# A change to a kernel

A Trainium2 kernel in raw Bass. Each change is traced through the code before it is run; then its result is given, and at the end why.

## The inputs

From the reference program:

~~~python
kernel_name = 'mk_flamingo_gated_d2_seqx_r8_09ebe9'
~~~

The reference program's inputs, by name, type and shape:

~~~text
x: float32 [2, 512, 128]
ctx_1024: float32 [2, 77, 128]
mask_Bx1xSxS2_ik1: int32 [2, 1, 512, 77]
g_xattn: float32 [2]
g_ffn: float32 [2]
L0_xattn_Wq: float32 [128, 128]
L0_xattn_bq: float32 [128]
L0_xattn_Wk: float32 [128, 128]
L0_xattn_bk: float32 [128]
L0_xattn_Wv: float32 [128, 128]
L0_xattn_bv: float32 [128]
L0_xattn_Wo: float32 [128, 128]
L0_xattn_bo: float32 [128]
L0_ffn_router_w: float32 [128, 8]
L0_ffn_w1: float32 [8, 128, 512]
L0_ffn_b1: float32 [8, 512]
L0_ffn_w2: float32 [8, 512, 128]
L0_ffn_b2: float32 [8, 128]
L0_ffn_sw1: float32 [128, 512]
L0_ffn_sb1: float32 [512]
L0_ffn_sw2: float32 [512, 128]
L0_ffn_sb2: float32 [128]
L1_xattn_Wv: float32 [128, 128]
L1_xattn_Wk: float32 [128, 128]
L1_xattn_Wq: float32 [128, 128]
L1_xattn_Wo: float32 [128, 128]
L1_xattn_bo: float32 [128]
L1_ffn_router_prob: float32 [4, 256, 4]
L1_ffn_norm_w: float32 [128]
L1_ffn_norm_b: float32 [128]
L1_ffn_q_w: float32 [128, 128]
L1_ffn_q_b: float32 [128]
L1_ffn_k_w: float32 [128, 128]
L1_ffn_k_b: float32 [128]
L1_ffn_v_w: float32 [128, 128]
L1_ffn_v_b: float32 [128]
L1_ffn_o_w: float32 [128, 128]
L1_ffn_o_b: float32 [128]
~~~

## The kernel

This version passes the check below. Parts that the changes do not touch are left out, as marked.

~~~python
from contextlib import ExitStack
import numpy as np
import concourse.bass as bass
from concourse import mybir
F32 = mybir.dt.float32
BF16 = mybir.dt.bfloat16
I32 = mybir.dt.int32
U16 = mybir.dt.uint16
F16 = mybir.dt.float16
ALU = mybir.AluOpType
ACT = mybir.ActivationFunctionType
AX = mybir.AxisListType
P = 128
B = 2
S = 512
D = 128
NT = B * S // P
TB = S // P
# ... lines 19 to 21 left out
E = 8
# ... lines 23 to 27 left out
NTOK = B * S
# ... lines 29 to 40 left out
D_MAX = {"A": [(1, 0), (1, 1), (1, 2)], "B": [(0, h) for h in range(4)],
# ... lines 42 to 46 left out
O_AT = [[(0, 0)], [(1, 0), (4, 3 * P)], [(2, 0), (5, 2 * P), (6, 3 * P)], [(3, 0), (7, 2 * P)]]
COLS = ["bqA", "bkA", "bqD", "bkD", "nw", "nb", "zero"] + [f"hm{i}" for i in range(4)] + ["hd0", "hd1"] + \
    [f"sb1_{c}" for c in range(FC)] + [f"b1_{k}" for k in range(E * FC)]
COL = {name: i for i, name in enumerate(COLS)}
# ... lines 51 to 70 left out
IN_TILES = [range(5 * (e // 2), 5 * (e // 2) + 3) if e % 2 == 0 else range(5 * (e // 2) + 3, 5 * (e // 2) + 5) for e in range(E)]
# ... lines 72 to 78 left out
WKB = 4
WARM_X = {("A", 0): 6, ("A", 1): 0, ("B", 0): 0, ("B", 1): 6, ("C", 0): 66, ("C", 1): 0, ("D", 0): 0, ("D", 1): 0}
def bank_jobs():
    jobs = []
    def add(who, *names):
        jobs.extend((name, who) for name in names)
    def mx(L, b, lo, hi):
        add("dve", *[("mx", L, b, n) for n in range(lo, hi)])
    def mxd(b, g):
        add("dve", *[("mxd", b, g, i) for i in range(len(D_MAX[g]))])
# ... lines 89 to 91 left out
    def first_unit_a():
# ... lines 93 to 100 left out
        add("dve", ("tm", "A", 0, 1))
    def first_unit_c():
        add("pe", ("fill", "C", 0))
        mx("C", 1, 0, 16)
        add("act", ("pv", "C", 0, 0))
        add("dve", ("nT", "C", 1))
        add("act", ("pv", "C", 0, 1))
        add("dve", ("tm", "C", 0, 0))
        add("pe", ("fill", "C", 1))
        add("dve", ("tm", "C", 0, 1))
# ... lines 111 to 114 left out
    add("act", ("xT", "A", 0))
    add("dve", ("some", 1), ("q", "A", 0))
    mx4("A")
    add("act", ("xT", "A", 1), ("v", "A"))
    add("dve", ("nT", "A", 0), ("q", "A", 1))
# ... lines 120 to 122 left out
    add("act", ("onT", "A", 0), ("pv", "A", 1, 0))
    add("dve", ("y", "A", 0), ("tm", "A", 1, 0))
    add("act", ("v", "C"), ("pv", "A", 1, 1))
    add("dve", ("tm", "A", 1, 1))
    add("act", ("onT", "A", 1), ("xT", "B", 0))
    add("dve", ("y", "A", 1), ("logits", 0))
    add("act", ("xT", "B", 1))
    add("dve", ("logits", 1), ("pos", 0), ("pos", 1), ("sh", 0), ("sh", 1))
    add("pe", ("fill", "B", 0))
    add("act", ("xg", 0), ("xg", 1))
    for e in range(E):
        if e + 2 < E:
            add("act", ("xg", e + 2))
        add("dve", *[("eo", i) for i in OUT_TILES[e]])
    add("act", ("xTh", "C", 0), ("xTh", "C", 1))
    mx4("C")
    add("act", ("xT", "C", 1))
    add("dve", ("nT", "C", 0))
    add("act", ("q", "C", 1))
# ... lines 142 to 167 stand in the diff
    add("act", ("h4", 1))
    add("dve", ("tm", "D", 0))
    wk_round("D", 1)
    add("act", ("pv", "D", 1))
    add("dve", ("onT", "D", 0), ("y", "D", 0), ("tm", "D", 1))
    add("act", ("onT", "D", 1))
    add("dve", ("y", "D", 1))
    return jobs
JOBS = bank_jobs()
# ... lines 177 to 183 stand in the diff
def build(nc, a, out):
    with ExitStack() as ctx:
        def sb(name, shape, dt=F32):
            return ctx.enter_context(nc.sbuf_tensor(name, shape, dt))
        def sem(name):
            return ctx.enter_context(nc.semaphore(name))
        def dram(name, shape, dt):
            return nc.dram_tensor(name, shape, dt, kind="Internal").ap()
        ts = ctx.enter_context(nc.psum_tensor("ts", [P, 4, 512], F32))
        wk = ctx.enter_context(nc.psum_tensor("wk", [P, WKB, 512], F32))
# ... lines 194 to 196 left out
        xT = sb("xT", [P, NTOK])
# ... lines 198 to 213 left out
        qT = [sb(f"qT{b}", [P, S]) for b in range(B)]
        kblk = {L: sb(f"kblk{L}", [P, B, 4, NK]) for L in "AC"}
        vst = {L: sb(f"vst{L}", [NK, 2 * B, 2, 4, 32]) for L in "AC"}
        hb = sb("hb", [P, 4])
        hbd = sb("hbd", [P, 2])
        tg = sb("tg", [P, 4])
        tgs = sb("tgs", [P, 1])
        bias = sb("bias", [P, 4, D])
# ... lines 222 to 240 left out
        fill = sb("fill", [P, D])
        kd = w1[:, :, :].rearrange("p e f -> p (e f)")[:, 0:B * 2 * S].rearrange("p (b v n) -> p b v n", b=B, v=2)
# ... lines 243 to 256 left out
        def col(name):
            at = PACK_AT["cols"][0] + COL[name]
            return pk[:, at:at + 1]
# ... lines 260 to 266 left out
        at, to = BPACK_AT["token"]
        token = bpk[:, at:to].bitcast(F16).rearrange("p (c t) -> p c t", c=2)
# ... lines 269 to 289 left out
        xs_d = dram("xs_d", [ROWS, D], F32)
        y_d = dram("y_d", [ROWS, D], F32)
        x_in = [sem(f"x_in{b}") for b in range(B)]
        mask_in, maskn_in, vrow_in = sem("mask_in"), sem("maskn_in"), sem("vrow_in")
        pk_in = [sem(f"pk_in{i}") for i in range(3)]
        bpk_in = [sem(f"bpk_in{i}") for i in range(2)]
        moe_in = [sem(f"moe_in{i}") for i in range(3)]
# ... lines 297 to 302 stand in the diff
        pol = sem("pool_chain")
        hb_ready, tg_ready, tgs_ready, bias_ready = sem("hb_ready"), sem("tg_ready"), sem("tgs_ready"), sem("bias_ready")
        mneg_ready, mnegn_ready = sem("mneg_ready"), sem("mnegn_ready")
        var_ready, rstd_ready, xn_ready, xb_ready = sem("var_ready"), sem("rstd_ready"), sem("xn_ready"), sem("xb_ready")
        job_mm, job_dve, job_act = sem("job_mm"), sem("job_dve"), sem("job_act")
        nsp_ready = sem("nsp_ready")
        s_mm, s_exp = sem("s_mm"), sem("s_exp")
        pv1_mm = sem("pv1_mm")
        x_moe = sem("x_moe")
        ex_ready, hot_ready, at_ready, dst_ready = (sem(n) for n in ("ex_ready", "hot_ready", "at_ready", "dst_ready"))
        slot_ready = sem("slot_ready")
        qh_mm, qh_act = sem("qh_mm"), sem("qh_act")
        hid_mm, hid_act = sem("hid_mm"), sem("hid_act")
        fill_src, fill_y, xs_out = (sem(n) for n in ("fill_src", "fill_y", "xs_out"))
        rows_mm, rows_ready = sem("rows_mm"), sem("rows_ready")
        xg_in = [sem(f"xg_in{e}") for e in range(E)]
        y_in = [sem(f"y_in{i}") for i in range(len(Y_PARTS))]
        y_scats = [sem(f"y_scat{i}") for i in range(OB)]
        out_sem, xg_first = sem("out_sem"), sem("xg_first")
        def done(*name):
            who, value = taken(JOB[name])
            return (job_dve if who == "dve" else job_act), value
        TS_ROUNDS = [(L, b, r) for L, b in UNITS for r in range(4) if WK_ROUNDS.get((L, b)) != r]
        def s_index(L, b, r):
            return TS_ROUNDS.index((L, b, r))
        def exps_done(L, b, r):
            if WK_ROUNDS.get((L, b)) == r:
                return done("s", L, b, 3)
            return s_exp, 2 * (s_index(L, b, r) + 1)
        block = ctx.enter_context(nc.Block())
        @block.sync
        def _(sp):
# ... lines 335 to 355 left out
            sp.dma_start(y_d[:, :].rearrange("(c t p) d -> p (c t) d", p=P, t=NT),
                         fill[:, :].unsqueeze(1).broadcast_to([P, 2 * NT, D])).then_inc(fill_y, 16)
# ... lines 358 to 368 left out
            for b in range(B):
                sp.wait_ge(*done("y", "D", b))
# ... lines 371 to 373 left out
        def _(pool):
# ... lines 375 to 388 left out
            def shift_rstd(L, b):
                own(pool.tensor_scalar(shift[:, :], mv[:, b, :, 0], -1.0, None, ALU.mult))
                pool.wait_ge(rstd_ready, LN[L, b] + 1)
                pool.tensor_tensor(shift[:, :], shift[:, :], rstd[:, b, 0, :], ALU.mult).then_inc(shift_ready, 1)
# ... lines 393 to 396 left out
            pool.tensor_scalar(nspA[:, :, 0:NK], maskn, 0.0, -1.0, ALU.is_equal, ALU.mult).then_inc(mnegn_ready, 1)
# ... lines 398 to 401 left out
            pool.memset(fill[:, :], 0.0).then_inc(fill_src, 1)
# ... lines 403 to 408 left out
            for name, (i, gate) in BIAS.items():
                pool.tensor_scalar(bias[:, i, :], pack(name), gate, None, ALU.mult).then_inc(bias_ready, 1)
# ... lines 411 to 429 left out
            def scatter(i):
                pool.wait_ge(*done("eo", i))
# ... lines 432 to 452 left out
            pool.wait_ge(job_mm, JOB["eo", ST - 1] + 1)
# ... lines 454 to 469 left out
        def _(pe):
            seen = [0]
            def bank(*name):
# ... lines 473 to 475 left out
                if n >= WKB:
                    who, value = taken(n - WKB)
                    if who != "pe":
                        pe.wait_ge(job_dve if who == "dve" else job_act, value)
# ... lines 480 to 484 left out
            def fill(L, b, n):
                keep_warm(bank("fill", L, b), n).then_inc(job_mm, 1)
            def after(*name):
                pe.wait_ge(*done(*name))
            def columns(L, b):
                return xTD[:, b, :] if L == "D" else xT[:, S * b:S * b + S]
            def transposes_x(L, b):
                w = bank("xT", L, b)
                keep_warm(w, WARM_X[L, b])
                for t in range(TB):
                    pe.wait_ge(xn_ready, TB * LN[L, b] + t + 1)
                    m = pe.transpose(w[:, P * t:P * t + P], xn[:, TB * b + t, :], ident)
                m.then_inc(job_mm, 1)
            def project(name, L, b, wait_products=0):
                w = bank(name, L, b)
                keep_warm(w, wait_products)
                after("xT", L, b)
                if name == "v":
                    for t in range(TB):
                        m = pe.matmul(w[:, P * t:P * t + P], columns(L, b)[:, P * t:P * t + P], pack("wvD"), start=True, stop=True)
                else:
                    m = pe.matmul(w, pack(f"w{name}{L}"), columns(L, b), start=True, stop=True)
                m.then_inc(job_mm, 1)
            def columns_and_queries_c():
                for h in range(2):
# ... lines 510 to 515 left out
                    m.then_inc(job_mm, 1)
# ... lines 517 to 521 left out
            def context_keys(L):
                w = bank("k", L)
                pe.matmul(w[:, 0:B * NK], pack(f"wk{L}"), ctxT, start=True, stop=True).then_inc(job_mm, 1)
            def context_values(L):
# ... lines 526 to 531 left out
                m.then_inc(job_mm, 1)
            def any_kept(b):
                w = bank("some", b)
                pe.wait_ge(mneg_ready, b + 1)
                pe.matmul(w, onesb[0:NK, :], mnegT[:, S * b:S * b + S], start=True, stop=True).then_inc(job_mm, 1)
            def maxima4(L, t):
                if t % 2 == 0:
                    first = JOB["mx4", L, t, 0]
                    banks = {(first + i) % WKB: bank("mx4", L, t, i) for i in range(4)}
                else:
                    banks = {j: ts[:, j, :] for j in range(4)}
                    if t == 3:
                        pe.wait_ge(mx4_out, 1 if L == "A" else 3)
                if L == "C":
                    if t >= 2:
                        keep_warm(banks[0], 1)
                    pe.wait_ge(qh_act, min(t, 1) + 1)
                if t == 0:
                    if L == "A":
                        keep_warm(banks[0], 3)
                        after("q", "A", 0)
                    after("k", L)
                if L == "A":
                    for j in range(4):
                        pe.matmul(banks[j][:, 0:4 * NK], mnegT[:, P * t:P * t + P], bpack("big4")[0:NK, :],
                                  start=True, stop=False, skip_group_check=True)
                for j in range(4):
                    m = pe.matmul(banks[j][:, 0:4 * NK], qT[0][32 * j:32 * j + 32, P * t:P * t + P],
                                  kblk[L][32 * j:32 * j + 32, 0, :, :].rearrange("p i k -> p (i k)"),
                                  start=(L == "C"), stop=True, skip_group_check=True)
                if t % 2 == 0:
                    m.then_inc(job_mm, 4)
                else:
                    m.then_inc(mx4_mm, 1)
            def maxima_a(lo, hi):
# ... lines 567 to 569 left out
                for n0 in range(lo, hi, 2):
                    banks = {n: bank("mx", "A", 1, n) for n in (n0, n0 + 1)}
                    for n, w in banks.items():
# ... lines 573 to 575 left out
                    for n, w in banks.items():
                        t, j = n // 4, n % 4
                        pe.matmul(w[:, 0:4 * NK], qT[1][32 * j:32 * j + 32, P * t:P * t + P],
                                  kblk["A"][32 * j:32 * j + 32, 1, :, :].rearrange("p i k -> p (i k)"),
                                  start=False, stop=True, skip_group_check=True).then_inc(job_mm, 1)
            def maxima_c(lo, hi):
                if lo == 0:
                    after("q", "C", 1)
                banks = {n: bank("mx", "C", 1, n) for n in range(lo, hi)}
                for n, w in banks.items():
                    t, j = n // 4, n % 4
                    pe.matmul(w[:, 0:4 * NK], qT[1][32 * j:32 * j + 32, P * t:P * t + P],
# ... lines 588 to 613 stand in the diff
                w = w.bitcast(BF16)
                pe.wait_ge(nsp_ready, UNIT[L, b] + 1)
                rows = MASKED_ROWS if L == "A" else P
                if L == "A":
                    pe.wait_ge(mnegn_ready, 1)
                for t in range(TB):
                    src = nspA[:, TB * b + t, 0:rows] if L == "A" else nsp[:, t, :]
                    m = pe.transpose(w[0:rows, P * t:P * t + P], src, identb)
                m.then_inc(job_mm, 1)
            def score_banks(L, b, r):
                if WK_ROUNDS.get((L, b)) == r:
                    return [bank("s", L, b, j) for j in range(4)], job_mm, 2
                n = s_index(L, b, r)
                if n > 0:
                    pe.wait_ge(s_exp, 2 * n)
                return [ts[:, j, :] for j in range(4)], s_mm, 1
            def scores(L, b, r):
                banks, full, count = score_banks(L, b, r)
                if r == 0:
                    after("nT", L, b)
                if L == "D":
                    for j in range(4):
                        for i, (h, at) in enumerate(D_BANKS[j]):
                            pe.matmul(banks[j][:, at:at + NQ[h]], kd[32 * j:32 * j + 32, b, h // 4, P * r:P * r + P],
                                      qT[b][32 * j:32 * j + 32, 0:NQ[h]], start=(i == 0), stop=False, skip_group_check=True)
                    for j in range(4):
                        for h, at in D_BANKS[j]:
                            m = pe.matmul(banks[j][:, at:at + NQ[h]], selD[32 * j:32 * j + 32, h // 4, :],
                                          nsT[b][32 * j:32 * j + 32, 0:NQ[h]], start=False, stop=True, skip_group_check=True)
                        if j % 2 == 1:
                            m.then_inc(full, count)
                    return
                for j in range(4):
                    pe.matmul(banks[j][0:NK, :], kblk[L][32 * j:32 * j + 32, b, r, :], qT[b][32 * j:32 * j + 32, :], start=True, stop=False)
                for j in range(4):
                    if L == "A":
                        m = pe.matmul(banks[j][0:NK, :], selA[0:MASKED_ROWS, 4 * j + r, :], nsT[b][0:MASKED_ROWS, :], start=False, stop=True)
                    else:
                        m = pe.matmul(banks[j][0:NK, :], selC[32 * j:32 * j + 32, r, :], nsT[b][32 * j:32 * j + 32, :], start=False, stop=True)
                    if j % 2 == 1:
                        m.then_inc(full, count)
            def scores_h4(b):
# ... lines 656 to 660 left out
                pe.matmul(w.rearrange("p (k q) -> p k q", k=TB), selD[0:32, 1, :], nsT[b][0:32, 0:P].unsqueeze(1).broadcast_to([32, TB, P]),
                          start=False, stop=True, skip_group_check=True).then_inc(job_mm, 1)
            def values(L, b, k):
# ... lines 664 to 671 left out
                m.then_inc(job_mm, 1)
            def values_d(w, b, kt):
                pe.wait_ge(*exps_done("D", b, kt))
                if kt == 0:
                    after("v", "D", b)
                    after("h4", b)
                p2 = pr[UNIT["D", b] % 2]
                for i in range(3):
                    for j in range(4):
                        if i < len(O_AT[j]):
                            h, at = O_AT[j][i]
                            src = P2H4 + P * kt if h == 4 else D_WIDTH * kt + P2AT[h]
                            m = pe.matmul(w[32 * j:32 * j + 32, at:at + NQ[h]], vst2[:, b, kt, h, :], p2[:, src:src + NQ[h]],
                                          start=(kt == 0 and i == 0), stop=(kt == TB - 1), skip_group_check=True)
                return m
            def token_major(L, b, k, wait_products=0):
# ... lines 688 to 692 left out
                m.then_inc(job_mm, 1)
            def channel_major(L, b, wait_products=0):
# ... lines 695 to 699 left out
                m.then_inc(job_mm, 1)
            def project_out(L, b, wait_products=0):
# ... lines 702 to 706 left out
                m.then_inc(job_mm, 1)
            def token_major_d(b, wait_products=0):
# ... lines 709 to 714 left out
                m.then_inc(job_mm, 1)
            def channel_major_d(b, wait_products=0):
# ... lines 717 to 722 left out
                m.then_inc(job_mm, 1)
            def project_out_d(b, wait_products=0):
# ... lines 725 to 730 left out
                m.then_inc(job_mm, 1)
            def logits(b):
# ... lines 733 to 738 left out
                m.then_inc(job_mm, 1)
            def positions(c, wait_products):
# ... lines 741 to 751 left out
                m.then_inc(job_mm, 1)
            def hidden(n, lhs, rhs, width):
                if n >= 4:
                    pe.wait_ge(hid_act, n - 3)
                elif n == 0:
                    pe.wait_ge(s_exp, 2 * (s_index("A", 1, 3) + 1))
                pe.matmul(ts[:, n % 4, 0:width], lhs, rhs, start=True, stop=True).then_inc(hid_mm, 1)
# ... lines 759 to 761 left out
            def shared_out(b, lo=0, hi=TB):
# ... lines 763 to 770 left out
                if hi == TB:
                    m.then_inc(job_mm, 1)
# ... lines 773 to 780 left out
            def gathered(e):
# ... lines 782 to 785 left out
                m.then_inc(job_mm, 1)
# ... lines 787 to 792 left out
            def expert_out(i):
# ... lines 794 to 802 left out
                m.then_inc(job_mm, 1)
# ... lines 804 to 881 left out
            fill("B", 0, 5)
# ... lines 883 to 897 left out
            transposes_max("C", 0, 2)
            project("q", "C", 1)
            first_unit_c()
            scores("C", 1, 0)
            channel_major("C", 0)
            project_out("C", 0, 3)
            scores("C", 1, 1)
# ... lines 905 to 950 stand in the diff
            scores("D", 1, 0)
            scores("D", 1, 1)
            scores("D", 1, 2)
            w = bank("pv", "D", 1)
            values_d(w, 1, 0).then_inc(job_mm, 1)
            channel_major_d(0)
            values_d(w, 1, 1)
            project_out_d(0)
            scores("D", 1, 3)
            values_d(w, 1, 2)
            values_d(w, 1, 3).then_inc(pv1_mm, 1)
# ... lines 962 to 965 left out
        def _(act):
            def job(*name):
                n = JOB[name]
                act.wait_ge(job_mm, n + 1)
                return wk[:, n % WKB, :]
            def copy_out(dst, *name):
                act.activation(dst, job(*name), ACT.Copy).then_inc(job_act, 1)
            def take_xT(L, b):
                copy_out(xT[:, S * b:S * b + S], "xT", L, b)
            def normalize(L, b):
                act.wait_ge(rstd_ready, LN[L, b] + 1)
                act.wait_ge(shift_ready, "ABC".index(L) + 1)
                for t in range(TB):
                    act.activation(xn[:, TB * b + t, :], x[:, TB * b + t, :], ACT.Identity, scale=rstd[:, b, 0, t:t + 1],
                                   bias=shift[:, t:t + 1]).then_inc(xn_ready, 1)
            def take_context_keys(L):
                w = job("k", L)[:, 0:B * NK].rearrange("p (b k) -> p b k", b=B)
                if L == "A":
                    act.wait_ge(hb_ready, 1)
                for i in range(4):
                    m = act.activation(kblk[L][:, :, i, :], w, ACT.Identity, scale=col(f"hm{i}"),
                                       bias=hb[:, i:i + 1] if L == "A" else col("zero"))
                m.then_inc(job_act, 1)
            def take_context_values(L):
# ... lines 990 to 993 left out
                m.then_inc(job_act, 1)
            def exps(L, b, r):
                u = UNIT[L, b] % 2
                for i in range(2):
                    if WK_ROUNDS.get((L, b)) == r:
                        n = JOB["s", L, b, 2 * i]
                        act.wait_ge(job_mm, n + 2)
                        src, out_of, count = wk[:, n % WKB:n % WKB + 2, :], job_act, 2
                    else:
                        act.wait_ge(s_mm, 2 * s_index(L, b, r) + i + 1)
                        src, out_of, count = ts[:, 2 * i:2 * i + 2, :], s_exp, 1
                    if L != "D":
                        m = act.activation(prs[u][0:NK, r, 2 * i:2 * i + 2, :], src[0:NK], ACT.Exp)
                    elif i == 0:
                        m = act.activation(pr[u][:, D_WIDTH * r:D_WIDTH * r + 1024].rearrange("p (c n) -> p c n", c=2), src, ACT.Exp)
                    else:
                        m = act.activation(pr[u][:, D_WIDTH * r + 1024:D_WIDTH * r + D_WIDTH].rearrange("p (c n) -> p c n", c=2),
                                           src[:, :, 0:384], ACT.Exp)
                    m.then_inc(out_of, count)
            def exp_h4(b):
                act.activation(pr[UNIT["D", b] % 2][:, P2H4:P2H4 + S], job("h4", b), ACT.Exp).then_inc(job_act, 1)
# ... lines 1015 to 1029 left out
                exps("A", 0, 0)
                exps("A", 0, 1)
                exps("A", 0, 2)
                copy_out(oT[0][:, 0, :], "pv", "A", 0, 0)
                exps("A", 0, 3)
                copy_out(oT[0][:, 1, :], "pv", "A", 0, 1)
            first_unit_a()
            exps("A", 1, 0)
            exps("A", 1, 1)
            exps("A", 1, 2)
            copy_out(onT[0][:, :], "onT", "A", 0)
            copy_out(oT[1][:, 0, :], "pv", "A", 1, 0)
            exps("A", 1, 3)
            take_context_values("C")
            copy_out(oT[1][:, 1, :], "pv", "A", 1, 1)
            act.wait_ge(*done("y", "A", 0))
# ... lines 1046 to 1048 left out
            act.wait_ge(*done("logits", 0))
            act.activation(gates[:, 0:TB, :], lg[:, 0:TB, :], ACT.Exp).then_inc(ex_ready, 1)
            take_xT("B", 1)
            act.wait_ge(*done("logits", 1))
            act.activation(gates[:, TB:NT, :], lg[:, TB:NT, :], ACT.Exp).then_inc(ex_ready, 1)
            for n in range(2 * FC):
                b, c = n // FC, n % FC
                act.wait_ge(hid_mm, n + 1)
                act.activation(hs[:, c, S * b:S * b + S], ts[:, n % 4, :], ACT.Silu, bias=col(f"sb1_{c}")).then_inc(hid_act, 1)
            for e in range(E):
                n = P * len(IN_TILES[e])
                at = P * IN_TILES[e][0]
                act.activation(xgT[:, at:at + n], job("xg", e)[:, 0:n], ACT.Copy).then_inc(job_act, 1)
                if e >= 3:
                    last = 5 * ((e - 3) // 2) + (2 if (e - 3) % 2 == 0 else 4)
                    act.wait_ge(job_mm, JOB["eo", last] + 1)
                for c in range(FC):
                    n = 2 * FC + FC * e + c
                    act.wait_ge(hid_mm, n + 1)
                    act.activation(he[:, e % 3, c, :], ts[:, n % 4, 0:CAP], ACT.Silu, bias=col(f"b1_{FC * e + c}")).then_inc(hid_act, 1)
            act.activation(table[:, :], col("zero"), ACT.Exp)
            for h in range(2):
                act.activation(xT[:, 2 * P * h:2 * P * h + 2 * P], job("xTh", "C", h)[:, 0:2 * P], ACT.Copy).then_inc(job_act, 1)
            for h in range(2):
                act.wait_ge(qh_mm, h + 1)
                act.activation(qT[0][:, 2 * P * h:2 * P * h + 2 * P], ts[:, 2 + h, 0:2 * P], ACT.Copy).then_inc(qh_act, 1)
            act.wait_ge(x_moe, 2)
            normalize("C", 1)
            take_xT("C", 1)
            copy_out(qT[1][:, :], "q", "C", 1)
            for r in range(4):
                exps("C", 0, r)
            copy_out(oT[0][:, 0, :], "pv", "C", 0, 0)
            copy_out(oT[0][:, 1, :], "pv", "C", 0, 1)
            for r in range(4):
# ... lines 1084 to 1099 stand in the diff
                exps("D", 1, r)
            act.wait_ge(pv1_mm, 1)
            w = job("pv", "D", 1)
            act.activation(oT[1][:, 0, 0:3 * P], w[:, 0:3 * P], ACT.Copy)
            act.activation(oT[1][0:96, 0, 3 * P:4 * P], w[0:96, 3 * P:4 * P], ACT.Copy).then_inc(job_act, 1)
            w = job("onT", "D", 1)
            for e in range(TB):
                n = D >> e
                m = act.activation(onT[1][0:n, P * e:P * e + P], w[0:n, P * e:P * e + P], ACT.Copy)
            m.then_inc(job_act, 1)
        @block.vector
        def _(v):
# ... lines 1112 to 1116 left out
            def job(*name):
                n = JOB[name]
                v.wait_ge(job_mm, n + 1)
                return wk[:, n % WKB, :]
            def norm_stats(L, b):
                for t in range(TB):
                    m = v.bn_stats(stats[:, t, :], x[:, TB * b + t, :])
                own(m)
                for t in range(TB):
                    m = v.bn_aggr(mv[:, b, t, :], stats[:, t, :])
                own(m)
                if L == "D":
                    v.tensor_scalar(ve[:, b, 1, :], mv[:, b, :, 1], 1.0 + EPS, EPS * EPS, ALU.mult, ALU.add)
                v.tensor_scalar(ve[:, b, 0, :], mv[:, b, :, 1], EPS, None, ALU.add).then_inc(var_ready, 1)
            def norm(L, b):
                v.wait_ge(rstd_ready, LN[L, b] + 1)
                for t in range(TB):
                    v.tensor_scalar(xn[:, TB * b + t, :], x[:, TB * b + t, :], mv[:, b, t, 0:1],
                                    rstd[:, b, 1 if L == "D" else 0, t:t + 1], ALU.subtract, ALU.mult).then_inc(xn_ready, 1)
            def take_maxima(L, b, lo, hi):
                for n in range(lo, hi):
                    t, j = n // 4, n % 4
# ... lines 1139 to 1161 stand in the diff
                    v.wait_ge(job_mm, JOB["mx", "C", 1, n + 1] + 1)
                    at = JOB["mx", "C", 1, n] % WKB
                    v.tensor_reduce(nmx[:, t, 4 * j:4 * j + 8].rearrange("p (j i) -> p j i", j=2),
                                    wk[:, at:at + 2, 0:4 * NK].rearrange("p j (i k) -> p j i k", k=NK),
                                    AX.X, ALU.max, negate=True).then_inc(job_dve, 2)
            def take_maxima4(L, t):
                if t % 2 == 0:
                    v.wait_ge(job_mm, JOB["mx4", L, t, 3] + 1)
                else:
                    v.wait_ge(mx4_mm, t // 2 + (1 if L == "A" else 3))
                m = v.tensor_reduce(nmx[:, t, :].rearrange("p (j i) -> p j i", j=4),
                                    (wk if t % 2 == 0 else ts)[:, :, 0:4 * NK].rearrange("p j (i k) -> p j i k", k=NK),
                                    AX.X, ALU.max, negate=True)
                if t % 2 == 0:
                    m.then_inc(job_dve, 4)
                else:
# ... lines 1178 to 1185 stand in the diff
                    v.wait_ge(*done("mx", L, b, H - 1))
                if L == "A":
                    src, rest = nmx[:, :, :], nmr[:, :, :]
                    dst = [nspA[:, TB * b:TB * b + TB, NK + H * s:NK + H * s + H] for s in range(3)]
                else:
                    k = 2 if L == "D" else 4
                    src, rest = (t[:, :, :].rearrange("p t h -> p (t h)")[:, 0:TB * 4 * k].rearrange("p (c i) -> p c i", i=k) for t in (nmx, nmr))
                    groups = nsp[:, :, :].rearrange("p t (j r) -> p (t j) r", r=32)
# ... lines 1194 to 1199 left out
            def take_nT(L, b):
                rows = MASKED_ROWS if L == "A" else P
                w = job("nT", L, b).bitcast(BF16)
                v.tensor_copy(nsT[b][0:rows, :], w[0:rows, 0:S]).then_inc(job_dve, 1)
            def mask_terms(b):
                if b == 0:
                    v.wait_ge(mask_in, 16)
                v.tensor_scalar(mnegT[:, S * b:S * b + S], maskT[:, S * b:S * b + S], 0.0, -1.0, ALU.is_equal, ALU.mult).then_inc(mneg_ready, 1)
            def take_any_kept(b):
                w = job("some", b)
                v.tensor_scalar(someB[b][:, :], w, 0.5 - NK, None, ALU.is_gt).then_inc(job_dve, 1)
            def take_q(b):
                w = job("q", "A", b)
                v.wait_ge(*done("some", b))
                v.scalar_tensor_tensor(qT[b][:, :], w, col("bqA"), someB[b][:, :], ALU.add, ALU.mult).then_inc(job_dve, 1)
            def divide(L, b, k):
                w = job("tm", L, b, k)
# ... lines 1217 to 1219 left out
                v.tensor_tensor(on[b][:, :, 64 * k:64 * k + 64].rearrange("p t (g d) -> p t g d", d=DH), wv[:, :, :, 0:DH],
                                rden[:, :].rearrange("p (t g) -> p t g", t=TB).unsqueeze(3).broadcast_to([P, TB, 8, DH]),
                                ALU.mult).then_inc(job_dve, 1)
            def divide_d(b):
                w = job("tm", "D", b)
# ... lines 1225 to 1229 left out
                for n0, k, dst in ((0, 8, o[:, 0:2, 0:64].rearrange("p t (j d) -> p t j d", d=DH2)),
# ... lines 1231 to 1239 left out
                    m = v.tensor_tensor(dst, src, by.broadcast_to([P] + ([2, 4] if k == 8 else [k]) + [DH2]), ALU.mult)
                m.then_inc(job_dve, 1)
            def residual(L, b):
                w = job("y", L, b)
                v.wait_ge(xb_ready, {"A": 0, "B": 2, "C": 4, "D": 6}[L] + b + 1)
                if L == "D":
                    for e in range(TB):
                        k = D >> e
                        o = xb[:, TB * b + e, 0:k]
                        m = v.scalar_tensor_tensor(o, w[:, P * e:P * e + k], tg[:, 3:4], o, ALU.mult, ALU.add)
                else:
                    g = 0 if L == "A" else 1
                    t = slice(TB * b, TB * b + TB)
                    m = v.scalar_tensor_tensor(x[:, t, :].rearrange("p t d -> p (t d)"), w, tg[:, g:g + 1],
                                               xb[:, t, :].rearrange("p t d -> p (t d)"), ALU.mult, ALU.add)
                m.then_inc(job_dve, 1)
                v.wait_ge(*done("y", L, b))
            def take_xT2(b):
                w = job("xT", "D", b)
                v.wait_ge(xTD_zero, b + 1)
                for t in range(TB):
                    n = D >> t
# ... lines 1262 to 1273 stand in the diff
                v.tensor_tensor(vst2[:, b, :, :, 0:DH2], w.rearrange("p (t h d) -> p t h d", t=TB, d=DH2),
                                pack("vbD").rearrange("p (h d) -> p h d", d=DH2).unsqueeze(1).broadcast_to([P, TB, H2, DH2]),
                                ALU.add).then_inc(job_dve, 1)
            def take_logits(b):
                w = job("logits", b)
                lv = w[:, 0:TB * E].rearrange("p (t e) -> p t e", e=E)
                t = slice(TB * b, TB * b + TB)
                own(v.tensor_reduce(best[:, t], lv, AX.X, ALU.max))
                v.tensor_tensor(lg[:, t, :], lv, best[:, t].unsqueeze(2).broadcast_to([P, TB, E]), ALU.subtract).then_inc(job_dve, 1)
            def take_onT(b):
                w = job("onT", "D", b)
# ... lines 1285 to 1287 left out
                m.then_inc(job_dve, 1)
# ... lines 1289 to 1292 left out
            hd = PACK_AT["cols"][0] + COL["hd0"]
            v.tensor_scalar(hb[:, :], pk[:, hm:hm + 4], col("bkA"), None, ALU.mult).then_inc(hb_ready, 1)
            v.tensor_scalar(hbd[:, :], pk[:, hd:hd + 2], col("bkD"), None, ALU.mult).then_inc(hb_ready, 1)
            v.wait_ge(x_in[0], 16)
            norm_stats("A", 0)
# ... lines 1298 to 1302 left out
            norm_stats("A", 1)
# ... lines 1304 to 1311 left out
            v.tensor_scalar(tgs[:, :], tg[:, 2:3], SHARED_SCALE, None, ALU.mult).then_inc(tgs_ready, 1)
# ... lines 1313 to 1328 left out
            def choose_first(b):
                t = slice(TB * b, TB * b + TB)
                v.wait_ge(*done("logits", b))
# ... lines 1332 to 1344 left out
            def slots(c):
# ... lines 1346 to 1348 left out
                if c == 0:
                    v.tensor_tensor(rt[:, c, :, :], wv, hotb[:, c, :, :], ALU.mult)
                    v.tensor_reduce(n1[:, :], w[:, NT * E:2 * NT * E].rearrange("p (t e) -> p e t", e=E), AX.X, ALU.add).then_inc(job_dve, 1)
                    v.wait_ge(*done("pos", 0))
                    v.tensor_scalar(n1[:, :], n1[:, :], float(CAP), None, ALU.min)
                else:
                    v.tensor_tensor(rt[:, c, :, :], wv, n1[:, :].unsqueeze(1).broadcast_to([P, NT, E]), ALU.add).then_inc(job_dve, 1)
                    v.wait_ge(*done("pos", 1))
# ... lines 1357 to 1362 left out
            def tile_columns(c):
# ... lines 1364 to 1366 left out
                v.tensor_tensor(hot_tok[:, c, :, :], tile_at[:, c, :, :],
                                token[:, c, :].unsqueeze(2).broadcast_to([P, NT, ST]), ALU.mult).then_inc(at_ready, 1)
# ... lines 1369 to 1383 left out
            v.tensor_scalar(unused[:, :], ts[:, 0, 0:ST], 0.0, NONE, ALU.is_equal, ALU.mult).then_inc(rows_ready, 1)
# ... lines 1385 to 1396 left out
            for b in range(B):
# ... lines 1398 to 1400 left out
                v.scalar_tensor_tensor(xv, w, tgs[:, 0:1], xv, ALU.mult, ALU.add).then_inc(job_dve, 1)
            v.wait_ge(moe_in[2], 16 * (E // 2 + 1))
            for i in range(ST):
# ... lines 1404 to 1412 left out
                m.then_inc(job_dve, 1)
            v.wait_ge(*done("sh", 1))
            def combine(i, c):
# ... lines 1416 to 1419 left out
                for t in range(lo, hi):
                    m = v.scalar_tensor_tensor(dst[:, t, :], y12[:, c, t, :], g12[:, c, t:t + 1], xb[:, t, :], ALU.mult, ALU.add)
# ... lines 1422 to 1430 left out
            norm_stats("C", 0)
# ... lines 1432 to 1434 left out
            norm_stats("C", 1)
# ... lines 1436 to 1438 left out
            take_nT("C", 0)
            take_maxima_c()
            split_maxima("C", 1)
            take_nT("C", 1)
            divide("C", 0, 0)
            divide("C", 0, 1)
            v.tensor_copy(onT[0][:, :], job("onT", "C", 0)).then_inc(job_dve, 1)
            residual("C", 0)
# ... lines 1447 to 1467 stand in the diff
            take_nT("D", 1)
            take_v2(1)
            divide_d(0)
            take_onT(0)
            residual("D", 0)
            divide_d(1)
            residual("D", 1)
# ... lines 1475 to 1479 left out
def layout(inp):
# ... lines 1481 to 1486 left out
    for name, value in (("bqA", inp["L0_xattn_bq"]), ("bkA", inp["L0_xattn_bk"]), ("bqD", inp["L1_ffn_q_b"][mat]),
# ... lines 1488 to 1491 left out
    for v in range(2):
        cols[part // DH2 % 2 == v, COL[f"hd{v}"]] = float(D) ** -0.5
# ... lines 1494 to 1556 left out
~~~

## The check

Each version is built for the chip and then run in the instruction-level simulator with its race detector on. The run must end, and the outputs must be finite and agree with the reference within bounds. A version can fail by a data race, a semaphore race, a deadlock, NaN or inf, wrong values, a read of memory that it has not written, or a refusal by the build. The simulator fills memory that was never written with NaN and refuses most reads of bytes that still belong to an earlier tile.

## Change 1, to the kernel above

~~~diff
--- before.py
+++ after.py
@@ -142,26 +142,28 @@
     first_unit_c()
     add("dve", ("onT", "C", 0), ("y", "C", 0))
     wk_round("C", 1)
-    add("pe", ("fill", "C", 2), ("fill", "C", 3))
+    add("pe", ("fill", "C", 2))
     add("dve", ("xT", "D", 0))
-    add("act", ("pv", "C", 1, 0), ("q", "D", 0), ("k", "D", 0), ("pv", "C", 1, 1))
-    add("dve", ("tm", "C", 1, 0))
+    add("act", ("pv", "C", 1, 0), ("q", "D", 0), ("k", "D", 0))
     mxd(0, "A")
-    add("dve", ("tm", "C", 1, 1))
+    add("act", ("pv", "C", 1, 1))
+    add("dve", ("tm", "C", 1, 0), ("tm", "C", 1, 1))
     add("act", ("onT", "C", 1))
+    add("dve", ("y", "C", 1))
     mxd(0, "C")
-    add("dve", ("y", "C", 1))
     mxd(0, "E")
-    add("dve", ("v", "D", 0))
-    add("pe", ("fill", "D", 0))
-    add("dve", ("nT", "D", 0))
+    add("dve", ("v", "D", 0), ("nT", "D", 0))
+    add("pe", ("fill", "C", 3), ("fill", "D", 0))
     add("act", ("h4", 0))
-    add("pe", ("fill", "D", 1), ("fill", "D", 2))
-    add("dve", ("xT", "D", 1), ("q", "D", 1), ("k", "D", 1))
-    add("pe", ("fill", "D", 3))
+    add("dve", ("xT", "D", 1))
+    add("pe", ("fill", "D", 1))
+    add("dve", ("q", "D", 1))
+    add("act", ("k", "D", 1))
+    add("pe", ("fill", "D", 2), ("fill", "D", 3))
     mxd(1, "A")
     mxd(1, "E")
     mxd(1, "C")
+    mxd(1, "B")
     add("dve", ("v", "D", 1))
     add("act", ("pv", "D", 0))
     add("dve", ("nT", "D", 1))
@@ -177,7 +179,13 @@
 JOB = {name: n for n, (name, _) in enumerate(JOBS)}
 WK_ROUNDS = {("A", 1): 1, ("C", 1): 2, ("D", 1): 1}
 assert all(JOB["s", L, b, 0] % 2 == 0 for L, b in WK_ROUNDS) and JOB["mx", "C", 1, 0] % 2 == 0
-assert all(JOB["mxd", b, g, 0] % WKB + len(D_MAX[g]) <= WKB for b in range(B) for g in "AC")
+IN_SCORE_BANKS = [(0, "B"), (0, "D"), (1, "D")]
+def d_heads(b, g):
+    if (b, g) == (1, "B"):
+        at = JOB["mxd", b, g, 0]
+        return [(0, (at + i) % WKB) for i in range(WKB)]
+    return D_MAX[g]
+assert all(JOB["mxd", b, g, 0] % WKB + len(D_MAX[g]) <= WKB for b in range(B) for g in "ACE")
 def taken(n):
     who = JOBS[n][1]
     return who, sum(1 for _, w in JOBS[:n + 1] if w == who)
@@ -297,6 +305,7 @@
         warm_ready, shift_ready = sem("warm_ready"), sem("shift_ready")
         mx4_mm, mx4_out = sem("mx4_mm"), sem("mx4_out")
         mxd_mm, mxd_out = sem("mxd_mm"), sem("mxd_out")
+        k_half = sem("k_half")
         half_ready, vst_zero, nsp_zero, xTD_zero = sem("half_ready"), sem("vst_zero"), sem("nsp_zero"), sem("xTD_zero")
         vst2_zero = sem("vst2_zero")
         dve = sem("dve_chain")
@@ -588,26 +597,28 @@
                               kblk["C"][32 * j:32 * j + 32, 1, :, :].rearrange("p i k -> p (i k)"),
                               start=True, stop=True).then_inc(job_mm, 1)
             def maxima_d(b, g, wait_products=2):
-                n = len(D_MAX[g])
-                if g in "ACE":
+                heads = d_heads(b, g)
+                n = len(heads)
+                if (b, g) in IN_SCORE_BANKS:
+                    banks = [ts[:, i, :] for i in range(n)]
+                    if (b, g) == (0, "D"):
+                        pe.wait_ge(mxd_out, 1)
+                    else:
+                        pe.wait_ge(s_exp, 2 * (s_index("CD"[b], 1 - b, 3) + 1))
+                else:
                     banks = [bank("mxd", b, g, i) for i in range(n)]
-                else:
-                    banks = [ts[:, i, :] for i in range(n)]
-                    if g == "B":
-                        pe.wait_ge(s_exp, 2 * (s_index("CD"[b], 1 - b, 3) + 1))
-                    else:
-                        pe.wait_ge(mxd_out, 2 * b + 1)
                 keep_warm(banks[0], wait_products)
                 if g == "A":
                     after("q", "D", b)
                     after("k", "D", b)
-                for w, (e, h) in zip(banks, D_MAX[g]):
+                    pe.wait_ge(k_half, b + 1)
+                for w, (e, h) in zip(banks, heads):
                     j, v = h % 4, h // 4
                     m = pe.matmul(w, qT[b][32 * j:32 * j + 32, P * e:P * e + P], kd[32 * j:32 * j + 32, b, v, :], start=True, stop=True)
-                if g in "ACE":
+                if (b, g) in IN_SCORE_BANKS:
+                    m.then_inc(mxd_mm, 1)
+                else:
                     m.then_inc(job_mm, n)
-                else:
-                    m.then_inc(mxd_mm, 1)
             def transposes_max(L, b, wait_products=0):
                 w = bank("nT", L, b)
                 keep_warm(w, wait_products)
@@ -905,46 +916,45 @@
             scores("C", 1, 2)
             scores("C", 1, 3)
             fill("C", 2, 1)
-            fill("C", 3, 1)
             transposes_x("D", 0)
             values("C", 1, 0)
             project("q", "D", 0)
             project("k", "D", 0)
+            maxima_d(0, "A", 1)
+            maxima_d(0, "B", 0)
             values("C", 1, 1)
             token_major("C", 1, 0)
-            maxima_d(0, "A", 1)
             token_major("C", 1, 1)
-            maxima_d(0, "B")
             channel_major("C", 1)
-            maxima_d(0, "C")
+            maxima_d(0, "D", 1)
             project_out("C", 1)
-            maxima_d(0, "D")
-            maxima_d(0, "E")
-            project("v", "D", 0)
-            fill("D", 0, 4)
-            transposes_max("D", 0, 3)
+            maxima_d(0, "C", 1)
+            maxima_d(0, "E", 2)
+            project("v", "D", 0, 1)
+            transposes_max("D", 0, 4)
+            fill("C", 3, 2)
+            fill("D", 0, 1)
             scores_h4(0)
+            transposes_x("D", 1)
             scores("D", 0, 0)
-            fill("D", 1, 3)
-            fill("D", 2, 3)
+            fill("D", 1, 1)
+            project("q", "D", 1)
+            project("k", "D", 1)
             scores("D", 0, 1)
-            transposes_x("D", 1)
-            project("q", "D", 1, 2)
-            project("k", "D", 1)
-            scores("D", 0, 2)
-            fill("D", 3, 2)
+            fill("D", 2, 1)
+            fill("D", 3, 1)
             maxima_d(1, "A", 0)
             maxima_d(1, "E", 0)
+            scores("D", 0, 2)
+            maxima_d(1, "C", 2)
             scores("D", 0, 3)
-            maxima_d(1, "C", 0)
+            maxima_d(1, "B", 1)
+            maxima_d(1, "D", 0)
             project("v", "D", 1)
-            maxima_d(1, "B", 0)
             w = bank("pv", "D", 0)
-            values_d(w, 0, 0)
-            values_d(w, 0, 1)
-            maxima_d(1, "D", 0)
-            values_d(w, 0, 2)
-            values_d(w, 0, 3).then_inc(job_mm, 1)
+            for kt in range(TB):
+                m = values_d(w, 0, kt)
+            m.then_inc(job_mm, 1)
             transposes_max("D", 1, 1)
             scores_h4(1)
             token_major_d(0)
@@ -1084,16 +1094,18 @@
                 exps("C", 1, r)
             copy_out(oT[1][:, 0, :], "pv", "C", 1, 0)
             act.activation(qT[0][:, :], job("q", "D", 0), ACT.Identity, bias=col("bqD")).then_inc(job_act, 1)
-            w = job("k", "D", 0)
+            def take_k2(b):
+                act.activation(kd[:, b, 0, :], job("k", "D", b), ACT.Identity, scale=col("hd0"), bias=hbd[:, 0:1]).then_inc(job_act, 1)
             act.wait_ge(hb_ready, 2)
-            for v in range(2):
-                m = act.activation(kd[:, 0, v, :], w, ACT.Identity, scale=col(f"hd{v}"), bias=hbd[:, v:v + 1])
-            m.then_inc(job_act, 1)
+            take_k2(0)
             copy_out(oT[1][:, 1, :], "pv", "C", 1, 1)
             copy_out(onT[1][:, :], "onT", "C", 1)
             exp_h4(0)
-            for r in range(TB):
-                exps("D", 0, r)
+            exps("D", 0, 0)
+            take_k2(1)
+            exps("D", 0, 1)
+            exps("D", 0, 2)
+            exps("D", 0, 3)
             copy_out(oT[0][:, 0, :], "pv", "D", 0)
             exp_h4(1)
             for r in range(TB):
@@ -1139,23 +1151,22 @@
                     v.tensor_reduce(nmx[:, t, 4 * j:4 * j + 4], job("mx", L, b, n)[:, 0:4 * NK].rearrange("p (i k) -> p i k", k=NK),
                                     AX.X, ALU.max, negate=True).then_inc(job_dve, 1)
             def take_maxima_d(b, g):
-                heads = D_MAX[g]
-                n = len(heads)
-                if g in "ACE":
+                e, h = D_MAX[g][0]
+                n = len(D_MAX[g])
+                if (b, g) in IN_SCORE_BANKS:
+                    v.wait_ge(mxd_mm, IN_SCORE_BANKS.index((b, g)) + 1)
+                    banks = ts[:, :, :]
+                else:
                     at = JOB["mxd", b, g, 0]
                     v.wait_ge(job_mm, at + n)
-                    banks = wk[:, at % WKB:at % WKB + n, :]
-                else:
-                    v.wait_ge(mxd_mm, 2 * b + (1 if g == "B" else 2))
-                    banks = ts[:, :, :]
-                e, h = heads[0]
+                    banks = wk[:, :, :] if n == WKB else wk[:, at % WKB:at % WKB + n, :]
                 c = H2 * e + 2 * (h % 4) + h // 4
                 dst = nmx[:, :, :].rearrange("p t h -> p (t h)")[:, c:c + 2 * n:2]
                 m = v.tensor_reduce(dst, banks, AX.X, ALU.max, negate=True)
-                if g in "ACE":
+                if (b, g) in IN_SCORE_BANKS:
+                    m.then_inc(mxd_out, 1)
+                else:
                     m.then_inc(job_dve, n)
-                else:
-                    m.then_inc(mxd_out, 1)
             def take_maxima_c():
                 for n in range(0, H, 2):
                     t, j = n // 4, n % 4
@@ -1178,8 +1189,8 @@
                     m.then_inc(mx4_out, 1)
             def split_maxima(L, b):
                 if L == "D":
-                    v.wait_ge(*done("mxd", b, "C" if b else "E", 2 if b else 0))
-                    v.wait_ge(mxd_out, 2 * b + 2)
+                    v.wait_ge(*done("mxd", b, "B" if b else "E", 3 if b else 0))
+                    v.wait_ge(mxd_out, 2 + b)
                 elif b == 0:
                     v.wait_ge(mx4_out, 2 if L == "A" else 4)
                 else:
@@ -1262,12 +1273,10 @@
                     m = v.tensor_scalar(xTD[0:n, b, P * t:P * t + P], w[0:n, P * t:P * t + P], col("nw")[0:n], col("nb")[0:n],
                                         ALU.mult, ALU.add)
                 m.then_inc(job_dve, 1)
-            def take_q2_k2():
+            def take_q2():
                 v.tensor_scalar(qT[1][:, :], job("q", "D", 1), col("bqD"), None, ALU.add).then_inc(job_dve, 1)
-                w = job("k", "D", 1)
-                for i in range(2):
-                    m = v.tensor_scalar(kd[:, 1, i, :], w, col(f"hd{i}"), hbd[:, i:i + 1], ALU.mult, ALU.add)
-                m.then_inc(job_dve, 1)
+            def take_k2(b):
+                v.tensor_scalar(kd[:, b, 1, :], job("k", "D", b), col("hd1"), hbd[:, 1:2], ALU.mult, ALU.add).then_inc(k_half, 1)
             def take_v2(b):
                 w = job("v", "D", b)
                 v.wait_ge(vst2_zero, 1)
@@ -1447,21 +1456,23 @@
             norm_stats("D", 0)
             norm("D", 0)
             take_xT2(0)
+            take_k2(0)
+            take_maxima_d(0, "A")
+            take_maxima_d(0, "B")
             divide("C", 1, 0)
-            take_maxima_d(0, "A")
             divide("C", 1, 1)
-            take_maxima_d(0, "B")
+            take_maxima_d(0, "D")
+            residual("C", 1)
+            norm_stats("D", 1)
             take_maxima_d(0, "C")
-            residual("C", 1)
-            take_maxima_d(0, "D")
             take_maxima_d(0, "E")
             split_maxima("D", 0)
             take_v2(0)
             take_nT("D", 0)
-            norm_stats("D", 1)
             norm("D", 1)
             take_xT2(1)
-            take_q2_k2()
+            take_q2()
+            take_k2(1)
             for g in "AECBD":
                 take_maxima_d(1, g)
             split_maxima("D", 1)
~~~

### Trace

1. The diff, in order.
 - `bank_jobs`: reorders jobs, moves `("fill","C",3)`, gives `("k","D",1)` to act, adds `mxd(1,"B")`.
 - `IN_SCORE_BANKS`, `d_heads`: (0,B), (0,D), (1,D) use `ts`; (1,B) moves to four `wk` banks. The assert gains E.
 - New semaphore `k_half`.
 - `maxima_d`: new bank choice, a new wait on `k_half`, changed waits on `mxd_out`, `s_exp`.
 - PE sequence: reordered.
 - ACT: `take_k2(b)` writes `kd[:, b, 0, :]`; `take_k2(1)` follows `exps("D",0,0)`.
 - DVE `take_maxima_d`: new semaphore indices.
 - `split_maxima`: waits for mxd B index 3 and `mxd_out` 2+b.
 - DVE `take_q2`, `take_k2(b)`: write `qT[1]` and `kd[:, b, 1, :]`.
 - DVE sequence: reordered.

2. Slots. Let x be the job number of `("fill","C",2)`. In the passing code (0,A) started at x+8 and (0,C) at x+13, three banks each. The old assert permits x%4 of 0 or 1 for the first and 3 or 0 for the second, so x%4=0. New numbers: fill x, xT x+1, pv x+2, q x+3, k x+4, A x+5..7, pv x+8, tm x+9 and x+10, onT x+11, y x+12, C x+13..15, E x+16, v x+17, nT x+18, fills x+19 and x+20, h4 x+21, xT x+22, fill x+23, q x+24, k x+25, fills x+26 and x+27, A x+28..30, E x+31, C x+32..34, B x+35..38, v x+39, pv x+40, nT x+41. Starts modulo 4 for A and C are 1, 1, 0, 0, so three banks fit. The old nT was x+37, so later jobs shift by exactly 4 and the parity assert for `s` keeps its result.

3. Does PE issue in job order? `fill("C",2)`, xT, pv, q, k, A, pv, tm, tm, onT, y, C, E, v, nT, `fill("C",3)`, `fill("D",0)`, h4, xT, `fill("D",1)`, q, k, two fills, A, E, C, B, v, pv, nT. It matches. ACT does pv, q, k, pv, onT, h4, k(1), pv, also in order. DVE does xT, A, two divides, y, C, E, v, nT, xT, q, then A, E, C, B. The later `take_nT` before `take_v2` is an unchanged inversion; `scores("D",1,0)` waits on nT's value, the larger one, so both have finished by then.

4. (1,B) in `wk`. It starts at x+35, bank 3, giving heads 3, 0, 1, 2 in issue order. Bank i therefore holds head i, and DVE's `wk[:, :, :]` writes columns 0, 2, 4, 6 in head order. The last matmul adds 4 and DVE waits `at + n`. The split waits on index 3. This closes.

5. `ts` groups. `mxd_mm` values 1, 2, 3 pair with (0,B), (0,D), (1,D). (0,D) waits `mxd_out` 1 before overwriting (0,B). `scores("D",0,0)` waits on nT(0), which needs a split after `mxd_out` 2. (1,D) waits for the exponentials of D,0 round 3, and split(1) waits 3. No overwrite is exposed.

6. Can the new order deadlock? PE A waits for `k_half` 1; DVE reaches `take_k2(0)` right after `take_xT2(0)`, and k needs only xT. PE issues (0,B) before pv, and DVE takes it before the divides. (0,D) is issued before `project_out`, and DVE takes it before the residual. `transposes_x("D",1)` needs `norm("D",1)`, which follows `take_nT("D",0)`, already issued on PE. `take_k2(1)` on ACT needs k(1), issued after scores D,0 round 0; `scores("D",0,1)` waits only on the exponentials of round 0. No cycle appears.

7. `kd` bytes: ACT writes half 0 and DVE half 1, disjoint in SBUF. A's matmuls wait on both `done("k","D",b)` and `k_half` b+1. Both writers waited on `job_mm`, behind the experts' reads of `w1`. ACT waits `hb_ready` 2; `hbd` was written by DVE, and DVE has since waited on increments of its own later instructions (`own`), which cover that write. Reads of `kd` are covered.

8. Reuse of the k bank. k(0) is bank 0; its next user is pv at x+8, issued after A, which waited on `k_half`. k(1) is bank 1; its next user is x+29, inside `maxima_d(1,"A")`. The preceding `keep_warm(banks[0], 0)` names bank 0, and the matmuls follow the `k_half` wait. Closed against a PE overwrite.

9. Two readers of that bank. ACT runs `act.activation(kd[:, b, 0, :], job("k", "D", b), ...)`; DVE runs `v.tensor_scalar(kd[:, b, 1, :], job("k", "D", b), ...)`. Each `job` waits only for `job_mm >= n+1`. For b=0 that is x+5 on both queues, then both read all 512 fp32 columns of bank 0 on all 128 partitions. Does anything place one before the other? ACT's prior waits are for q and `hb_ready`; DVE's prior work is `take_xT2(0)`. `k_half` is waited on only by PE, and ACT's `job_act` increment for k is not waited on by DVE before its read. For b=1, ACT has passed `exps("D",0,0)` and DVE `take_q2()`; again only `job_mm >= x+26` stands before each. The Trainium skill (PSUM — Partial Sum Buffer) says that ScalarE and VectorE reading the same bank and quadrant at once raises `PSUM_COLLISION`, reads against reads included, and colliding readers mostly get wrong data. Removed code had one engine read both halves: ACT for b=0, DVE for b=1. The change therefore opens this pair.

10. Other moved work. `norm_stats("D",1)` follows `residual("C",1)`, which ends with a wait on its own y result, so x is complete. It writes mv and ve for batch 1, and the `var_ready` order stays D0, D1. `take_q2` writes `qT[1]` after q(1), behind PE's scores C,1 reads. Operands are fp32 SBUF outputs with `[P,1]` scalars, legal on both engines. One semaphore is a small addition.

11. Weighing. Slots, counts, queue order and `kd` readiness close. The unclosed place is step 9, where ACT and DVE wake on the same matmul and read one PSUM bank with nothing between them, twice. The forecast is a data race in the form of a PSUM bank conflict. The remaining doubt is whether the race detector flags a pair of reads, which change no bytes; if it does not, nothing else found would stop the version.

Verdict before the run: it fails with a data race (chance of passing: 42 in 100).

### Result

The version failed with a data race.

~~~text
PsumBankConflict: PSUM bank conflict (core 0): Activation READ(wk) and the earlier DVE READ(wk) both use PSUM bank 4, partitions 0-31, and nothing orders them: the earlier instruction is DVE instruction #264 and engine Activation is only synchronized with DVE instructions through #263.
Prior Instruction I-2619 : DVE TensorScalarPtr wait:S[job_mm]>=137 out=[dt.float32@w1_set+512:[[4096, 128], [1, 512]]] in=[dt.float32@wk_set:[[2048, 128], [1, 512]], dt.float32@pk_set+140:[[2575, 128], [1, 1]], dt.float32@hbd_set+1:[[2, 128], [1, 1]]] op0=AluOpType.mult reverse0=False op1=AluOpType.add reverse1=False apply_transpose=False is_tensor_scalar_addr=False is_scalar_tensor_tensor=False is_tensor_tensor_scan=False negate_second_output=False  update:S[k_half]++1
Current Instruction I-2093 : ACT Activation wait:S[job_mm]>=137 out=[dt.float32@w1_set:[[4096, 128], [1, 512]]] in=[dt.float32@wk_set:[[2048, 128], [1, 512]], dt.float32@hbd_set:[[2, 128], [1, 1]], dt.float32@pk_set+139:[[2575, 128], [1, 1]], 0] func=ActivationFunctionType.Identity  update:S[job_act]++1
~~~

## Trying a fix

Step 9 found this. The message is its b=0 case: DVE instruction #264, the `kd[:, 0, 1, :]` half, and the ACT read both wake at `job_mm` 137, on `wk` bank 0 (PSUM bank 4). ACT must wait for `k_half` b+1; that orders both batches.

~~~diff
--- before.py
+++ after.py
@@ -1096,4 +1096,5 @@
             act.activation(qT[0][:, :], job("q", "D", 0), ACT.Identity, bias=col("bqD")).then_inc(job_act, 1)
             def take_k2(b):
+                act.wait_ge(k_half, b + 1)
                 act.activation(kd[:, b, 0, :], job("k", "D", b), ACT.Identity, scale=col("hd0"), bias=hbd[:, 0:1]).then_inc(job_act, 1)
             act.wait_ge(hb_ready, 2)
~~~

`k_half` is raised by the DVE read itself, so ACT's read of the same bank now follows it, for both batches. The new risk is a deadlock. DVE reaches `take_k2(b)` needing only q and k products that PE issues before ACT's k job matters, so no cycle closes. Both `k_half` increments come from DVE in order, so a second waiter is harmless. What remains is a second fault hidden behind this stop. Chance of passing: 86 in 100.

The patched version passed the check.

The run confirms that ACT's wait on `k_half` clears the reported conflict and that the run ends without deadlock, for both batches; the patched version was not run on a chip. The patch cures the fault. The try was too short on the deadlock: to reach `take_k2(1)` DVE needs more than the q and k products, since the maxima of batch 0, `residual("C", 1)` and `take_xT2(1)` stand before it and wait for other products; the passing run shows that no cycle closes through them. It gives up the overlap of the two reads of each k bank but keeps the split of `kd` halves between engines. PE's own `k_half` wait is now implied by ACT's `job_act` increment and could go.

## Why change 1 failed

The rule comes from the message and from the Trainium skill (PSUM — Partial Sum Buffer): two engines on one bank and quadrant need an order, reads against reads included, although their outputs are disjoint. Before change 1 each k bank had a single reading engine, ACT for b=0 and DVE for b=1, so no pair existed. By the same page, reads that overlap on a chip raise `PSUM_COLLISION` and mostly get wrong data.

The trace in hindsight. Step 9 decided it, and it holds: both queues wait only for the k product, and only PE waits on `k_half`. The result settles the doubt in step 11 whether the detector flags a pair of reads: it does. Step 1 is wrong on one detail that decides nothing: `split_maxima` waits for B index 3 only for b=1, and for b=0 it still waits for E index 0. The b=1 conflict of step 9 was never reported by a run, since the failing run stopped at b=0; in the patched version the same wait line orders both batches.

To carry over. When a change splits the evacuation of one PSUM bank between ScalarE and VectorE and both read the same quadrant of it, check that a wait orders the two reads against each other, even if both only read and their outputs are disjoint. A semaphore that only the later TensorE consumer waits on does not do that.
